# A change to a kernel

A Trainium2 kernel in raw Bass. Each change is traced through the code before it is run; then its result is given, and at the end why.

## The kernel

This version passes the check below. Parts that the changes do not touch are left out, as marked.

~~~python
from contextlib import ExitStack, contextmanager
import concourse.bass as bass
from concourse import mybir
F32 = mybir.dt.float32
F16 = mybir.dt.float16
BF16 = mybir.dt.bfloat16
I32 = mybir.dt.int32
ALU = mybir.AluOpType
ACT = mybir.ActivationFunctionType
AX = mybir.AxisListType
RMAX = bass.bass_isa.ReduceOp.max
P = 128
# ... lines 13 to 18 stand in the diff
CG = P // W
ROWS = CG * W
GB = ROWS // CG
BATCH = 7
# ... lines 23 to 25 left out
LEAK = 0.2
FAR = 1.0e6
def graph_layers(nc, x, src, dst, edge_type, W_msg, b_msg, edge_embed, W_ih, W_hh, b_ih, b_hh,
                 fc_weight, attn, eps, out):
    N, D = x.shape
# ... lines 31 to 33 left out
    NG = -(-E // (P * GROUP))
    TILES = NG * GROUP
    QN = QUAD * NODES
    NQ = -(-N // QN)
    NTL = NQ * QUAD
    SPANS = -(-N // P)
    NPAD = NTL * NODES
    MAXB = NG * SPANS
    KW = -(-(MAXB + 1) // P)
    GC = NG - 1
    CT = GC * GROUP
    CGN = CT // CG
    NBK = -(-CT // ROWS)
    CTX = NBK * P
    LO = P - NT
    HI = -(-N // LO)
    HW = HI * W
    PW = 3 * D + NT
    XROW = PW + 1
    WIDE = max(NPAD, NTL * D, HI * ROWS, 4 * CTX)
    assert CT == CGN * CG and CGN % 2 == 0 and (2 * CG) % RING == 0 and (2 * CG) % CB == 0
    assert N + P <= NPAD + 1 and HW <= 512 and PW <= 512 and NBK <= 16 and 3 * CTX <= NTL * D
    assert N * 2203 < 2 ** 24 and all(n * 2203 >> 18 == n // LO for n in range(N))
    rows = nc.dram_tensor("rows", [NPAD, 2 * D], F32).ap()
    parts = nc.dram_tensor("parts", [NPAD, 3 * D], BF16).ap()
    first_of = nc.dram_tensor("first_of", [1, P * KW], I32).ap()
# ... lines 60 to 65 stand in the diff
            return ctx.enter_context(nc.sbuf_tensor(name, shape, dt))
        def psum(name, shape, dt, ctx):
            return ctx.enter_context(nc.psum_tensor(name, shape, dt))
        def sem(name):
            return whole.enter_context(nc.semaphore(name))
        nodes = sb("nodes", [NODES, NTL, D], F32)
        work = sb("work", [P, WIDE], F32)
        sums = sb("sums", [P, max(NPAD, 4 * CTX)], F32)
        small_rows = sb("small_rows", [P, max(NPAD, HI * D)], F32)
        counts = small_rows[0:NT, :]
        src_tab = sb("src_tab", [P, TILES], I32)
        bodies_i = sb("bodies_i", [P, 1], I32)
        trips_i = sb("trips_i", [P, 1], I32)
        skip_i = sb("skip_i", [P, 1], I32)
        iota_f = sb("iota_f", [P, P], F32)
        ident = sb("ident", [P, P], F32)
        ident_b = sb("ident_b", [P, P], BF16)
# ... lines 83 to 94 left out
        dl = sb("dl", [P, GROUP], F32)
        idx = sb("idx", [P, NC, CHUNK], I32)
        chunk_begun = sem("chunk_begun")
        @contextmanager
        def every_body(eng):
            bodies = eng.value_load(bodies_i[0:1, 0:1], min_val=1, max_val=MAXB)
            with eng.Fori(0, bodies) as k:
                yield k
        def node_of(eng, k):
            return eng.value_load(first_of[:, bass.ds(k, 1)], min_val=0, max_val=N - 1)
        def column(eng, k):
            return eng.value_load(column_of[:, bass.ds(k, 1)], min_val=0, max_val=TILES - GROUP)
# ... lines 107 to 114 left out
        with ExitStack() as ph:
# ... lines 116 to 187 left out
            turned = sem("turned0")
# ... lines 189 to 209 left out
            with nc.Block() as block:
                @block.sync
                def _(sp):
# ... lines 213 to 230 left out
                    for tab_i, edges in ((dst_i, dst), (src_tab, src), (type_i, edge_type)):
# ... lines 232 to 235 left out
                        at = full * P * GROUP
# ... lines 237 to 260 left out
                def _(pool):
# ... lines 262 to 287 left out
                def _(act):
# ... lines 289 to 330 left out
                def _(pe):
                    def turn(what):
                        for b in range(NBK):
                            t = pe.transpose(in_banks(b), what[:, b, :], ident[0:ROWS, 0:ROWS])
                        t.then_inc(turned, 1)
# ... lines 336 to 349 left out
                    for g in range(GB):
                        mm = pe.matmul(small_ps[0:ROWS, 256 + g * NBK:256 + (g + 1) * NBK],
# ... lines 352 to 361 left out
                def _(dve):
# ... lines 363 to 525 left out
        with layer0 as ph:
# ... lines 527 to 529 left out
            now = sb("now", [P, 2, 3, CG], F32, ph)
# ... lines 531 to 543 left out
            at_now = sb("at_now", [P, 1], I32, ph)
# ... lines 545 to 560 left out
            body_in = sem("body_in")
            body_begun = sem("body_begun")
# ... lines 563 to 578 left out
            with nc.Block() as block:
                @block.sync
                def _(sp):
# ... lines 582 to 587 left out
                    body, bodies, tmp = (sp.alloc_register(f"{name}_left") for name in ("body", "bodies", "tmp"))
                    sp.reg_mov(body, sp.value_load(skip_i[0:1, 0:1], min_val=1, max_val=MAXB))
                    sp.reg_mov(bodies, sp.value_load(bodies_i[0:1, 0:1], min_val=1, max_val=MAXB))
                    with every_left(sp) as k:
                        at_body = sp.snap(body, min_val=0, max_val=P * KW - 1)
                        col = column(sp, at_body)
# ... lines 594 to 611 left out
                def _(pool):
                    pool.memset(nodes[:, ft:NTL, :], 0.0).then_inc(nodes_set, 1)
                    pool.memset(sums[:, 0:NPAD], 0.0).then_inc(zeroed0, 1)
                    pool.memset(counts[:, 0:NPAD], 0.0).then_inc(zeroed0, 1)
                    with every_left(pool) as k:
                        for c in range(NC):
                            pool.wait_ge(idx_in[c], 16 * k + 16)
                            pool.sem_inc(chunk_begun, 1)
                            for i in range(CHUNK):
                                pool.indirect_dma_start(
                                    got[:, c, i, :], None, x,
                                    bass.IndirectOffsetOnAxis(ap=idx[:, c, i:i + 1], axis=0)
                                ).then_inc(gathered[c], 16)
                @block.vector
                def _(dve):
# ... lines 627 to 639 left out
                    def base_of(g):
                        return dve.value_load(base_i[:].rearrange("o b g -> o (b g)")[:, bass.ds(g, 1)],
                                              min_val=0, max_val=N - 1)
                    def make_pair(k, first):
                        for h in range(2):
# ... lines 645 to 648 left out
                            at = None if first else base_of(g - 2)
# ... lines 650 to 682 left out
                    with every_left(dve) as k:
# ... lines 684 to 687 left out
                        at = dve.value_load(at_now[0:1, 0:1], min_val=0, max_val=N - 1)
# ... lines 689 to 711 left out
                def _(act):
# ... lines 713 to 746 left out
                def _(pe):
                    def apply(g, h, b0, b1):
                        for b in range(b0, b1):
                            mm = pe.matmul(span_ps[0:ROWS, h, 0:PW], cols_sb[:, h, b, :], x_parts[:, b, 0:PW],
# ... lines 751 to 791 left out
                    with every_left(pe) as k:
                        for c in range(NC):
# ... lines 794 to 797 left out
                            for i in range(CHUNK):
# ... lines 799 to 801 left out
                                mm = pe.matmul(sum_ps[:, 0:P], got[:, c, i, :], hot[:, c % 2, i, :],
                                               start=(n == 0), stop=(n == GROUP - 1))
                            mm.then_inc(summed, 1)
        with ExitStack() as ph:
            msg = sb("msg", [P, QN], F32, ph)
            r_s = sb("r_s", [P, QN], F32, ph)
# ... lines 808 to 827 left out
            with nc.Block() as block:
                @block.tensor
                def _(pe):
# ... lines 831 to 854 left out
                def _(act):
# ... lines 856 to 861 left out
                    with act.Fori(0, NQ) as q:
# ... lines 863 to 866 left out
                        act.activation(r_s[:], r_ps[:, 0:QN], ACT.Sigmoid, bias=brz[:, 0:1]).then_inc(r_done, 1)
                        act.wait_ge(gates, 3 * q + 6)
                        act.wait_ge(y_done, 4 * q + 4)
                        act.activation(z_s[:], z_ps[:, 0:QN], ACT.Sigmoid, bias=brz[:, 1:2]).then_inc(z_done, 1)
                        act.wait_ge(pre_done, 2 * q + 4)
                        act.activation(n_s[:], t_s[:], ACT.Tanh, bias=bih[:, 2:3]).then_inc(n_done, 1)
                @block.vector
                def _(dve):
                    dve.sem_inc(pre_done, 2)
                    dve.sem_inc(y_done, 4)
                    with dve.Fori(0, NQ) as q:
# ... lines 878 to 880 left out
                        dve.scalar_tensor_tensor(out=t_s[:], in0=h_ps[:, 0:QN], scalar=bhh[:, 2:3], in1=r_s[:],
                                                 op0=ALU.add, op1=ALU.mult).then_inc(pre_done, 1)
                        dve.wait_ge(pre_done, 2 * q + 3)
                        dve.tensor_tensor(t_s[:], t_s[:], i_ps[:, 0:QN], ALU.add).then_inc(pre_done, 1)
                        dve.wait_ge(n_done, q + 1)
                        dve.wait_ge(z_done, q + 2)
                        dve.tensor_tensor(d_s[:], work[:, cols], n_s[:], ALU.subtract).then_inc(y_done, 1)
                        dve.wait_ge(y_done, 4 * q + 5)
                        dve.tensor_tensor(d_s[:], d_s[:], z_s[:], ALU.mult).then_inc(y_done, 1)
                        dve.wait_ge(y_done, 4 * q + 6)
                        dve.tensor_tensor(d_s[:], d_s[:], n_s[:], ALU.add).then_inc(y_done, 1)
                        dve.wait_ge(y_done, 4 * q + 7)
                        dve.tensor_tensor(work[:, cols], work[:, cols], d_s[:], ALU.add).then_inc(y_done, 1)
        with ExitStack() as ph:
# ... lines 895 to 901 left out
            with nc.Block() as block:
                @block.tensor
                def _(pe):
                    for q in range(NQ):
                        pe.wait_ge(y_copied, q + 1)
                        for i in range(QUAD):
                            tile = q * QUAD + i
                            pe.matmul(deg_ps[:, tile:tile + 1], counts[:, tile * NODES:(tile + 1) * NODES],
                                      ones[0:NT, :], start=True, stop=True)
                            t = pe.transpose(y_ps[:, q % 2, i, :], work[:, tile * NODES:(tile + 1) * NODES], ident[:])
                        t.then_inc(y_turned, 1)
                @block.scalar
                def _(act):
                    act.sem_inc(y_copied, 2)
                    for q in range(NQ):
                        act.wait_ge(y_turned, q + 1)
                        act.copy(nodes[:, q * QUAD:(q + 1) * QUAD, :], y_ps[:, q % 2, :, :]).then_inc(y_copied, 1)
                    act.wait_ge(spread, 1)
                    act.activation(rstd[:], rstd[:], ACT.Sqrt).then_inc(spread, 1)
                @block.vector
                def _(dve):
                    for q in range(NQ):
                        dve.wait_ge(y_copied, q + 3)
                        if q:
                            dve.wait_ge(aggr_done, QUAD * q)
                        for i in range(QUAD):
                            dve.bn_stats(stats[:, i, :], nodes[:, q * QUAD + i, :]).then_inc(stats_done, 1)
                        for i in range(QUAD):
                            dve.wait_ge(stats_done, QUAD * q + i + 1)
                            dve.bn_aggr(moments[:, q * QUAD + i, :], stats[:, i, :]).then_inc(aggr_done, 1)
                    dve.wait_ge(aggr_done, NTL)
                    dve.tensor_scalar(rstd[:], moments[:, :, 1], LN_EPS, None, ALU.add).then_inc(spread, 1)
                    dve.tensor_scalar(rdeg[:], deg_ps[:, 0:NTL], 1.0, None, ALU.max).then_inc(stats_done, 1)
                    dve.wait_ge(stats_done, NTL + 1)
# ... lines 936 to 943 stand in the diff
                    for b in range(2):
                        quad(h, b)
            if NQ % 2:
                quad(NQ // 2, 0)
        proj = work[0:NODES, 0:NTL * D].rearrange("p (t f) -> p t f", f=D)
        with ExitStack() as ph:
# ... lines 950 to 955 stand in the diff
            f_turned = sem("f_turned")
            f_copied = sem("f_copied")
            p_done = sem("p_done")
            p_copied = sem("p_copied")
# ... lines 960 to 966 stand in the diff
            with nc.Block() as block:
# ... lines 968 to 973 stand in the diff
                                                  rstd[:, t:t + 1], ALU.subtract, ALU.mult).then_inc(normed, 1)
                        if q >= 2:
                            n = q - 2
                            b, pr = n % 2, proj[:, n * QUAD:(n + 1) * QUAD, :]
                            dve.wait_ge(p_copied, n + 3)
                            dve.tensor_tensor(rest[:, b, :, :], pr, split[:, b, :, 0, :], ALU.subtract
                                              ).then_inc(cut, 1)
                            dve.wait_ge(cut, 3 * n + 1)
                            dve.tensor_copy(split[:, b, :, 1, :], rest[:, b, :, :]).then_inc(cut, 1)
                            dve.wait_ge(cut, 3 * n + 2)
                            dve.tensor_tensor(split[:, b, :, 2, :], rest[:, b, :, :], split[:, b, :, 1, :],
                                              ALU.subtract).then_inc(cut, 1)
                @block.tensor
                def _(pe):
# ... lines 988 to 993 stand in the diff
                            t = pe.transpose(f_ps[:, b, i * NODES:(i + 1) * NODES],
                                             nodes[:, q * QUAD + i, :],
                                             ident[0:NODES, 0:NODES])
# ... lines 997 to 999 left out
                        for i in range(QUAD):
                            mm = pe.matmul(p_ps[:, b, i, :], f_s[:, b, i * NODES:(i + 1) * NODES], wT[:, 1, :],
                                           start=True, stop=True)
                        mm.then_inc(p_done, 1)
                @block.scalar
                def _(act):
                    act.sem_inc(f_copied, 2)
                    act.sem_inc(p_copied, 2)
                    def copy_quad(h, b):
                        q = h * 2 + b
                        act.wait_ge(f_turned, q + 1)
                        act.wait_ge(p_done, q + 1)
                        act.copy(f_s[:, b, :], f_ps[:, b, 0:QN]).then_inc(f_copied, 1)
                        act.wait_ge(p_done, q + 3)
                        act.copy(proj[:, bass.ds(q * QUAD, QUAD), :], p_ps[:, b, :, :])
# ... lines 1015 to 1024 stand in the diff
                        q = h * 2 + b
                        t = bass.ds(q * QUAD, QUAD)
                        sp.wait_ge(normed, QUAD * q + QUAD)
                        sp.dma_start(rows_q[:, t, D:2 * D], nodes[:, t, :]).then_inc(feat_out, 16)
                        sp.wait_ge(p_copied, q + 3)
                        sp.dma_start(rows_q[:, t, 0:D], proj[:, t, :]).then_inc(proj_out, 16)
# ... lines 1031 to 1252 stand in the diff
            m_turned = sem("m_turned")
            steps = sem("steps")
            spread = sem("spread1")
            finished = sem("finished")
# ... lines 1257 to 1259 left out
            HERE = NTL * 3 // 4 // QUAD * QUAD + QUAD if NQ > 4 else NTL
            def normalise(eng, tiles, done):
                for t in tiles:
                    eng.tensor_scalar(nodes[:, t, :], nodes[:, t, :], moments[:, t, 0:1], rstd[:, t:t + 1],
                                      ALU.subtract, ALU.mult).then_inc(done, 1)
            with nc.Block() as block:
                @block.tensor
                def _(pe):
                    for q in range(NQ):
                        if q >= 2:
                            pe.wait_ge(steps, S * (q - 2) + 2)
                        for i in range(QUAD):
                            tile = q * QUAD + i
                            t = pe.transpose(m_ps[:, q % 2, i, :], sums[:, tile * NODES:(tile + 1) * NODES], ident[:])
                        t.then_inc(m_turned, 1)
                @block.scalar
                def _(act):
                    act.wait_ge(spread, 1)
                    act.activation(rstd[:], rstd[:], ACT.Sqrt).then_inc(spread, 1)
                @block.vector
                def _(dve):
                    dve.sem_inc(steps, 1)
                    for q in range(NQ):
# ... lines 1283 to 1285 left out
                        dve.tensor_tensor(mean_s[:], m_ps[:, q % 2, :, :],
                                          rdeg[:, t].unsqueeze(2).to_broadcast([NODES, QUAD, D]), ALU.mult
                                          ).then_inc(steps, 1)
                        dve.wait_ge(steps, S * q + 2)
                        dve.scalar_tensor_tensor(out=nodes[:, t, :], in0=nodes[:, t, :], scalar=c_x[:],
                                                 in1=mean_s[:], op0=ALU.mult, op1=ALU.add).then_inc(steps, 1)
# ... lines 1292 to 1297 left out
                    dve.wait_ge(steps, S * NQ + 1)
                    dve.tensor_scalar(rstd[:], moments[:, :, 1], LN_EPS, None, ALU.add).then_inc(spread, 1)
# ... lines 1300 to 1302 left out
                    dve.sem_inc(spread, 1)
                    normalise(dve, range(0, HERE), finished)
                @block.gpsimd
                def _(pool):
                    pool.wait_ge(spread, 4)
                    normalise(pool, range(HERE, NTL), finished_pool)
                @block.sync
                def _(sp):
                    n = 0
                    starts = sorted(range(0, ft, 4), key=lambda t: t - (HERE if t >= HERE else 0))
                    for at in starts:
                        m = min(4, ft - at)
                        if at >= HERE:
                            sp.wait_ge(finished_pool, at - HERE + m)
                        else:
                            sp.wait_ge(finished, at + m)
                        sp.dma_start(out[at * NODES:(at + m) * NODES, :].rearrange("(t p) f -> p t f", p=NODES),
                                     nodes[:, at:at + m, :]).then_inc(stored, 16)
# ... lines 1321 to 1346 left out
~~~

## The check

Each version is built for the chip and then run in the instruction-level simulator with its race detector on. The run must end, and the outputs must be finite and agree with the reference within bounds. A version can fail by a data race, a semaphore race, a deadlock, NaN or inf, wrong values, a read of memory that it has not written, or a refusal by the build. The simulator fills memory that was never written with NaN and refuses most reads of bytes that still belong to an earlier tile.

## Change 1, to the kernel above

~~~diff
--- before.py
+++ after.py
@@ -13,6 +13,11 @@
 CHUNK = 7
 NC = 4
 GROUP = CHUNK * NC
+STEP = 4
+NS = GROUP // STEP
+EXPAND = 5
+TURN = 6
+HALF = 3
 NODES = P
 QUAD = 4
 W = 6
@@ -60,6 +65,8 @@
     column_of = nc.dram_tensor("column_of", [1, P * KW], I32).ap()
     first_row = nc.dram_tensor("first_row", [1, P * KW], F32).ap()
     dst_rows = nc.dram_tensor("dst_rows", [P, TILES], F32).ap()
+    NBT = -(-TILES // P)
+    dst_row = nc.dram_tensor("dst_row", [1, NBT * P * P], F32).ap()
     dst_left = nc.dram_tensor("dst_left", [TILES, P], F32).ap()
     with ExitStack() as whole:
         def sb(name, shape, dt, ctx=whole):
@@ -936,8 +943,6 @@
                     dve.reciprocal(rdeg[:], rdeg[:])
                     dve.wait_ge(spread, 2)
                     dve.reciprocal(rstd[:], rstd[:])
-        first_f = sb("first_f", [P, P * KW], F32)
-        dst_f = sb("dst_f", [P, TILES], F32)
         def each_quad(eng, quad):
             if NQ > 1:
                 with eng.Fori(0, NQ // 2) as h:
@@ -950,6 +955,14 @@
             f_s = sb("f_s", [P, 2, QN], F32, ph)
             rest = sb("rest", [NODES, 2, QUAD, D], F32, ph)
             split = sb("split", [NODES, 2, QUAD, 3, D], BF16, ph)
+            dst_f = sb("dst_f", [P, TILES], F32, ph)
+            d_row = sums[:, 0:NBT * P].rearrange("p (b e) -> p b e", e=P)
+            d_ps = psum("d_ps", [P, NBT, P], F32, ph)
+            d_in = sem("d_in")
+            d_turned = sem("d_turned")
+            d_copied = sem("d_copied")
+            d_out = sem("d_out")
+            full_b, last_m = TILES // P, TILES % P
             f_ps = psum("f_ps", [P, 2, 512], F32, ph)
             p_ps = psum("p_ps", [NODES, 2, QUAD, D], F32, ph)
             normed = sem("normed")
@@ -960,7 +973,6 @@
             cut = sem("cut")
             feat_out = sem("feat_out")
             proj_out = sem("proj_out")
-            first_in = sem("first_in")
             parts_out = [sem(f"parts_out{b}") for b in range(2)]
             rows_q = rows[0:NTL * NODES, :].rearrange("(t p) f -> p t f", p=NODES)
             parts_q = parts[0:NTL * NODES, :].rearrange("(t p) (s f) -> p t s f", p=NODES, s=3)
@@ -968,6 +980,12 @@
                 @block.vector
                 def _(dve):
                     for q in range(NQ + 2):
+                        if q == min(4, NQ):
+                            dve.wait_ge(d_turned, 1)
+                            if last_m:
+                                dve.tensor_copy(d_row[0:last_m, full_b, :], d_ps[0:last_m, full_b, :]
+                                                ).then_inc(d_copied, 1)
+                            dve.tensor_copy(d_row[:, 0:full_b, :], d_ps[:, 0:full_b, :]).then_inc(d_copied, 1)
                         if q < NQ:
                             for t in range(q * QUAD, (q + 1) * QUAD):
                                 dve.tensor_scalar(nodes[:, t, :], nodes[:, t, :], moments[:, t, 0:1],
@@ -988,6 +1006,12 @@
                     pe.sem_inc(p_done, 2)
                     for q in range(NQ):
                         b = q % 2
+                        if q == min(2, NQ - 1):
+                            pe.wait_ge(d_in, 16)
+                            for j in range(NBT):
+                                m = min(P, TILES - j * P)
+                                t = pe.transpose(d_ps[0:m, j, :], dst_f[:, j * P:j * P + m], ident[:])
+                            t.then_inc(d_turned, 1)
                         pe.wait_ge(normed, QUAD * q + QUAD)
                         pe.wait_ge(f_copied, q + 1)
                         for i in range(QUAD):
@@ -1015,10 +1039,19 @@
                         act.wait_ge(parts_out[b], 16 * h + 16)
                         act.copy(split[:, b, :, 0, :], p_ps[:, b, :, :]).then_inc(p_copied, 1)
                     each_quad(act, copy_quad)
+                @block.gpsimd
+                def _(pool):
+                    pool.wait_ge(d_copied, 1 + (last_m > 0))
+                    pool.dma_start(dst_row[:, 0:full_b * P * P].rearrange("o (b p e) -> p (o b) e", p=P, e=P),
+                                   d_row[:, 0:full_b, :]).then_inc(d_out, 16)
+                    if last_m:
+                        pool.dma_start(dst_row[:, full_b * P * P:full_b * P * P + last_m * P]
+                                       .rearrange("o (p e) -> (o p) e", e=P), d_row[0:last_m, full_b, :]
+                                       ).then_inc(d_out, 16)
+                    pool.wait_ge(d_out, 16 * (1 + (last_m > 0)))
                 @block.sync
                 def _(sp):
-                    sp.dma_start(first_f[:], first_row.to_broadcast([P, P * KW])).then_inc(first_in, 16)
-                    sp.dma_start(dst_f[:], dst_rows).then_inc(first_in, 16)
+                    sp.dma_start(dst_f[:], dst_rows).then_inc(d_in, 16)
                     for b in range(2):
                         sp.sem_inc(parts_out[b], 16)
                     def store_quad(h, b):
@@ -1031,222 +1064,283 @@
                         sp.wait_ge(cut, 3 * q + 3)
                         sp.dma_start(parts_q[:, t, :, :], split[:, b, :, :, :]).then_inc(parts_out[b], 16)
                     each_quad(sp, store_quad)
-                    sp.wait_ge(first_in, 32)
                     sp.wait_ge(feat_out, 16 * NQ)
                     sp.wait_ge(proj_out, 16 * NQ)
                     for b in range(2):
                         sp.wait_ge(parts_out[b], 16 * ((NQ + 1 - b) // 2) + 16)
         with ExitStack() as ph:
-            got = sb("got1", [P, NC, CHUNK, 2 * D], F32, ph)
-            hot = sb("hot1", [P, NC, CHUNK, P], BF16, ph)
-            hot_t = sb("hot_t", [P, 2, CHUNK, P], BF16, ph)
-            whot = sb("whot", [P, 2, CHUNK, P], F32, ph)
-            win_in = sb("win_in", [P, 3, D], BF16, ph)
-            win = sb("win", [P, 3, D], BF16, ph)
-            s_s = sb("s_s", [P, CHUNK, D], F32, ph)
-            l_s = sb("l_s", [P, CHUNK, D], F32, ph)
-            pr_s = sb("pr_s", [P, CHUNK, D], F32, ph)
-            q_s = sb("q_s", [P, NC, CHUNK], F32, ph)
-            e_s = sb("e_s", [P, NC, CHUNK], F32, ph)
-            gate_s = sb("gate_s", [P, NC, CHUNK], F32, ph)
-            eg_s = sb("eg_s", [P, NC, CHUNK], F32, ph)
-            w_s = sb("w_s", [P, NC, CHUNK], F32, ph)
-            hot_ps = psum("hot_ps", [P, 2, 1024], BF16, ph)
-            er_ps = psum("er_ps", [P, 2, 1024], F32, ph)
+            got = sb("got1", [P, NS, STEP, 2 * D], F32, ph)
+            whot = sb("whot", [P, NS, STEP, P], F32, ph)
+            hot_t = sb("hot_t", [P, NS, STEP * P], BF16, ph)
+            dst_b = work[:, 0:NS * STEP * P].rearrange("p (c e) -> p c e", c=NS)
+            apart1 = sb("apart1", [P, STEP * P], BF16, ph)
+            idx1 = sb("idx1", [P, NS, STEP], I32, ph)
+            win = sb("win", [P, 2, 3, D], BF16, ph)
+            dl_in = sb("dl_in", [P, GROUP], F32, ph)
+            first_dl = sb("first_dl", [P, 1], F32, ph)
+            first_t = sb("first_t", [P, 1], F32, ph)
+            at_now = sb("at_now1", [P, 1], I32, ph)
+            less = sb("less", [P, 1], F32, ph)
+            pos = sb("pos", [P, 1], F32, ph)
+            one1 = sb("one1", [P, 1], F32, ph)
+            l_s = sb("l_s", [P, STEP, D], F32, ph)
+            r_s = sb("r_s1", [P, STEP, D], F32, ph)
+            pr_s = sb("pr_s", [P, STEP, D], F32, ph)
+            q_s = sb("q_s", [P, NS, STEP], F32, ph)
+            e_s = sb("e_s", [P, NS, STEP], F32, ph)
+            gate_s = sb("gate_s", [P, NS, STEP], F32, ph)
+            eg_s = sb("eg_s", [P, NS, STEP], F32, ph)
+            w_s = sb("w_s", [P, NS, STEP], F32, ph)
+            er_ps = psum("er_ps", [P, NS, STEP * D], F32, ph)
             sum_ps = psum("sum_ps1", [P, 512], F32, ph)
-            idx_in = [sem(f"idx_in1_{c}") for c in range(NC)]
-            gathered = [sem(f"gathered1_{c}") for c in range(NC)]
-            win_loaded = sem("win_loaded")
-            win_copied = sem("win_copied")
-            dl_done = sem("dl_done1")
+            idx_in = [sem(f"idx_in1_{c}") for c in range(NS)]
+            gathered = [sem(f"gathered1_{c}") for c in range(NS)]
+            dst_in = [sem(f"dst_in1_{c}") for c in range(NS)]
+            first_in = sem("first_in")
+            body_in = sem("body_in1")
+            win_in = [sem(f"win_in{h}") for h in range(2)]
+            less_done = sem("less_done")
+            apart_done = sem("apart_done1")
             hot_done = sem("hot_done1")
-            turned = sem("turned")
-            hot_copied = sem("hot_copied")
             er_done = sem("er_done")
+            q_done = sem("q_done")
+            gate_done = sem("gate_done")
             s_done = sem("s_done")
-            q_done = sem("q_done")
+            leaked = sem("leaked")
             l_done = sem("l_done")
             e_done = sem("e_done")
-            gate_done = sem("gate_done")
             eg_done = sem("eg_done")
             w_done = sem("w_done")
+            dl_done = sem("dl_done1")
             whot_done = sem("whot_done")
             summed = sem("summed1")
             zeros_set = sem("zeros_set")
-            added = sem("added1")
+            added = [sem(f"added1_{h}") for h in range(2)]
+            body_begun = sem("body_begun1")
+            LATE = 2
             with nc.Block() as block:
                 @block.sync
                 def _(sp):
-                    sp.dma_start(win_in[:].rearrange("p s f -> p (s f)"), parts[bass.ds(node_of(sp, 0), P), :]
-                                 ).then_inc(win_loaded, 16)
-                    first_col = column(sp, 0)
-                    for c in range(NC):
-                        sp.dma_start(idx[:, c, :], src_tab[:, bass.ds(first_col + c * CHUNK, CHUNK)]
-                                     ).then_inc(idx_in[c], 16)
+                    def load_first(k):
+                        sp.dma_start(first_t[:], first_row[:, bass.ds(k, 1)].to_broadcast([P, 1])).then_inc(first_in, 16)
+                    def load_dst(c, col):
+                        sp.dma_start(dst_b[:, c, :],
+                                     dst_row[:, bass.ds(col * P + c * STEP * P, STEP * P)].to_broadcast([P, STEP * P])
+                                     ).then_inc(dst_in[c], 16)
+                    def load_idx(c, col):
+                        sp.dma_start(idx1[:, c, :], src_tab[:, bass.ds(col + c * STEP, STEP)]).then_inc(idx_in[c], 16)
+                    def load_window(h, at):
+                        sp.dma_start(win[:, h, :, :].rearrange("p s f -> p (s f)"), parts[bass.ds(at, P), :]
+                                     ).then_inc(win_in[h], 16)
+                    col = column(sp, 0)
+                    load_first(0)
+                    for c in range(NS):
+                        load_idx(c, col)
+                        load_dst(c, col)
+                    at_first = node_of(sp, 0)
+                    for h in range(2):
+                        load_window(h, at_first)
                     with every_body(sp) as k:
-                        at = node_of(sp, k + 1)
-                        col = column(sp, k + 1)
-                        sp.wait_ge(win_copied, k + 1)
-                        sp.dma_start(win_in[:].rearrange("p s f -> p (s f)"), parts[bass.ds(at, P), :]
-                                     ).then_inc(win_loaded, 16)
-                        for c in range(NC):
-                            sp.wait_ge(gathered[c], 16 * CHUNK * k + 16 * CHUNK)
-                            sp.dma_start(idx[:, c, :], src_tab[:, bass.ds(col + c * CHUNK, CHUNK)]
-                                         ).then_inc(idx_in[c], 16)
+                        sp.wait_ge(less_done, k + 1)
+                        sp.sem_inc(body_begun, 1)
+                        load_first(k + 1)
+                        col = column(sp, k)
+                        sp.wait_ge(dl_done, k + 1)
+                        sp.sem_inc(body_begun, 1)
+                        sp.dma_start(dl_in[:], dst_rows[:, bass.ds(col, GROUP)]).then_inc(body_in, 16)
+                        sp.dma_start(first_dl[:], first_row[:, bass.ds(k, 1)].to_broadcast([P, 1])).then_inc(body_in, 16)
+                        sp.dma_start(at_now[0:1, 0:1], first_of[:, bass.ds(k, 1)]).then_inc(body_in, 16)
+                        col_next = column(sp, k + 1)
+                        at_next = node_of(sp, k + 1)
+                        for c in range(NS):
+                            if c in (0, HALF + 1):
+                                sp.wait_ge(er_done, NS * k + (HALF if c == 0 else NS) + 1)
+                                sp.sem_inc(body_begun, 1)
+                                load_window(c > 0, at_next)
+                            sp.wait_ge(apart_done, NS * k + c + 1)
+                            sp.sem_inc(body_begun, 1)
+                            load_dst(c, col_next)
+                            sp.wait_ge(gathered[c], 16 * STEP * k + 16 * STEP)
+                            sp.sem_inc(body_begun, 1)
+                            load_idx(c, col_next)
+                        sp.sem_inc(body_begun, 1)
+                    bodies = sp.value_load(bodies_i[0:1, 0:1], min_val=1, max_val=MAXB)
+                    sp.wait_ge(first_in, bodies * 16 + 16)
+                    for h in range(2):
+                        sp.wait_ge(win_in[h], bodies * 16 + 16)
+                    for c in range(NS):
+                        sp.wait_ge(dst_in[c], bodies * 16 + 16)
+                        sp.wait_ge(idx_in[c], bodies * 16 + 16)
+                    sp.sem_inc(body_begun, 1)
                 @block.gpsimd
                 def _(pool):
                     with every_body(pool) as k:
-                        for c in range(NC):
+                        for c in range(NS):
                             pool.wait_ge(idx_in[c], 16 * k + 16)
                             pool.sem_inc(chunk_begun, 1)
-                            pool.wait_ge(summed, NC * k + c + 1)
+                            pool.wait_ge(summed, NS * k + c + 1)
                             pool.sem_inc(chunk_begun, 1)
-                            for i in range(CHUNK):
+                            for i in range(STEP):
                                 pool.indirect_dma_start(
                                     got[:, c, i, :], None, rows,
-                                    bass.IndirectOffsetOnAxis(ap=idx[:, c, i:i + 1], axis=0)
+                                    bass.IndirectOffsetOnAxis(ap=idx1[:, c, i:i + 1], axis=0)
                                 ).then_inc(gathered[c], 16)
+                            if c in (HALF - 1, NS - 2):
+                                pool.wait_ge(gathered[c], 16 * STEP * k + 16 * STEP)
+                                pool.sem_inc(chunk_begun, 1)
                 @block.vector
                 def _(dve):
-                    def relative(k, col):
-                        dve.tensor_scalar(dl[:], dst_f[:, bass.ds(col, GROUP)],
-                                          first_f[:, bass.ds(k, 1)], None, ALU.subtract).then_inc(dl_done, 1)
-                    def one_hot(c, k):
-                        dve.wait_ge(whot_done, NC * k + c + 1)
-                        dve.tensor_tensor(
-                            hot[:, c, :, :],
-                            iota_f[:].unsqueeze(1).to_broadcast([P, CHUNK, P]),
-                            dl[:, c * CHUNK:(c + 1) * CHUNK].unsqueeze(2).to_broadcast([P, CHUNK, P]),
-                            ALU.is_equal).then_inc(hot_done, 1)
-                    def add_body(at, k):
-                        dve.wait_ge(summed, NC * k + NC)
+                    def weigh(c, n):
+                        dve.wait_ge(w_done, n + 2)
+                        dve.wait_ge(summed, n + 1)
+                        for i in range(STEP):
+                            at = c * STEP + i
+                            m = dve.tensor_scalar(whot[:, c, i, :], iota_f[:], dl[:, at:at + 1], w_s[:, c, i:i + 1],
+                                                  ALU.is_equal, ALU.mult)
+                        m.then_inc(whot_done, 1)
+                    def add_half(h, at, k):
+                        dve.wait_ge(summed, NS * k + (NS if h else HALF))
+                        dve.wait_ge(added[1 - h], k + h)
                         dve.tensor_tensor(sums[:, bass.ds(at, P)], sums[:, bass.ds(at, P)],
-                                          sum_ps[:, 0:P], ALU.add).then_inc(added, 1)
-                    dve.memset(got[:, NC - 1, :, D:2 * D], 0.0).then_inc(zeros_set, 1)
-                    dve.memset(whot[:, 1, :, :], 0.0).then_inc(zeros_set, 1)
+                                          sum_ps[:, h * P:h * P + P], ALU.add).then_inc(added[h], 1)
+                    dve.memset(got[:, NS - LATE:NS, :, D:2 * D], 0.0).then_inc(zeros_set, 1)
+                    dve.memset(whot[:, NS - LATE:NS, :, :], 0.0).then_inc(zeros_set, 1)
                     dve.memset(sums[:, 0:NPAD], 0.0).then_inc(zeros_set, 1)
-                    relative(0, column(dve, 0))
+                    dve.memset(w_s[:, NS - 1, :], 0.0).then_inc(zeros_set, 1)
+                    dve.memset(one1[:], 1.0).then_inc(zeros_set, 1)
+                    dve.tensor_tensor_reduce(pr_s[:, 0, :], ident[:], iota_f[:], -1.0, 0.0,
+                                             ALU.mult, ALU.add, pos[:]).then_inc(zeros_set, 1)
+                    dve.memset(dl[:], -1.0).then_inc(dl_done, 1)
+                    dve.wait_ge(zeros_set, 6)
                     dve.wait_ge(dl_done, 1)
-                    one_hot(0, 0)
-                    one_hot(1, 0)
-                    one_hot(2, 0)
-                    dve.wait_ge(zeros_set, 3)
-                    dve.sem_inc(q_done, 2)
-                    before = dve.alloc_register("before")
+                    dve.sem_inc(w_done, 1)
+                    dve.sem_inc(whot_done, 1)
+                    dve.sem_inc(l_done, LATE)
+                    before, now = dve.alloc_register("before"), dve.alloc_register("now")
                     dve.reg_mov(before, 0)
+                    dve.reg_mov(now, 0)
                     with every_body(dve) as k:
-                        for c in range(NC):
-                            n = NC * k + c
+                        for c in range(NS):
+                            n = NS * k + c
                             el = got[:, c, :, 0:D]
-                            er = er_ps[:, c % 2, 0:CHUNK * D].rearrange("p (i f) -> p i f", f=D)
-                            dve.wait_ge(gathered[c], 16 * CHUNK * k + 16 * CHUNK)
-                            dve.wait_ge(er_done, n + NC + 1)
-                            dve.tensor_tensor(s_s[:], el, er, ALU.add).then_inc(s_done, 1)
-                            for i in range(CHUNK):
+                            er = er_ps[:, c, :].rearrange("p (i f) -> p i f", f=D)
+                            dve.wait_ge(gathered[c], 16 * STEP * k + 16 * STEP)
+                            dve.wait_ge(er_done, n + 2)
+                            for i in range(STEP):
                                 mm = dve.tensor_tensor_reduce(pr_s[:, i, :], el[:, i, :], er[:, i, :], 1.0, 0.0,
                                                               ALU.mult, ALU.add, q_s[:, c, i:i + 1])
                             mm.then_inc(q_done, 1)
-                            dve.wait_ge(s_done, n + 1)
-                            dve.scalar_tensor_tensor(out=l_s[:], in0=s_s[:], scalar=LEAK, in1=s_s[:],
-                                                     op0=ALU.mult, op1=ALU.max).then_inc(l_done, 1)
+                            dve.wait_ge(q_done, n + 1)
+                            dve.tensor_tensor(er, el, er, ALU.add).then_inc(s_done, 1)
                             if c == 1:
-                                col = column(dve, k + 1)
-                                dve.wait_ge(hot_done, NC * k + NC)
-                                relative(k + 1, col)
+                                dve.wait_ge(body_in, 48 * k + 48)
+                                dve.wait_ge(whot_done, n + 1)
+                                dve.sem_inc(body_begun, 1)
+                                dve.reg_mov(now, dve.value_load(at_now[0:1, 0:1], min_val=0, max_val=N - 1))
+                                dve.tensor_scalar(dl[:], dl_in[:], first_dl[:], None, ALU.subtract
+                                                  ).then_inc(dl_done, 1)
                                 dve.wait_ge(dl_done, k + 2)
-                            one_hot((c + 3) % NC, k + (c + 3) // NC)
-                            dve.wait_ge(l_done, n + 1)
-                            for i in range(CHUNK):
+                            weigh((c - 1) % NS, n - 1)
+                            if c == 1:
+                                add_half(0, dve.snap(before, min_val=0, max_val=N - 1), k)
+                            if c == HALF + 1:
+                                add_half(1, dve.snap(before, min_val=0, max_val=N - 1), k)
+                                dve.reg_mov(before, now)
+                            dve.wait_ge(leaked, n + 1)
+                            dve.tensor_tensor(l_s[:], r_s[:], er, ALU.max).then_inc(l_done, 1)
+                            dve.wait_ge(l_done, n + 1 + LATE)
+                            for i in range(STEP):
                                 mm = dve.tensor_tensor_reduce(l_s[:, i, :], l_s[:, i, :], a_all[:], 1.0, 0.0,
                                                               ALU.mult, ALU.add, e_s[:, c, i:i + 1])
                             mm.then_inc(e_done, 1)
-                            if c == 0:
-                                add_body(dve.snap(before, min_val=0, max_val=N - 1), k)
-                                dve.reg_mov(before, node_of(dve, k))
                             dve.wait_ge(gate_done, n + 1)
                             dve.wait_ge(e_done, n + 1)
                             dve.tensor_tensor(eg_s[:, c, :], e_s[:, c, :], gate_s[:, c, :], ALU.mult
                                               ).then_inc(eg_done, 1)
-                    add_body(dve.snap(before, min_val=0, max_val=N - 1),
-                             dve.value_load(bodies_i[0:1, 0:1], min_val=1, max_val=MAXB))
+                    bodies = dve.value_load(bodies_i[0:1, 0:1], min_val=1, max_val=MAXB)
+                    weigh(NS - 1, bodies * NS - 1)
+                    for h in range(2):
+                        add_half(h, dve.snap(before, min_val=0, max_val=N - 1), bodies)
                 @block.scalar
                 def _(act):
-                    def copy_hot(c, k):
-                        n = NC * k + c
-                        act.wait_ge(turned, n + 1)
-                        act.wait_ge(er_done, n + NC - 1)
-                        act.copy(hot_t[:, c % 2, :, :],
-                                 hot_ps[:, c % 2, 0:CHUNK * P].rearrange("p (i e) -> p i e", e=P)
-                                 ).then_inc(hot_copied, 1)
-                    def copy_window(k):
-                        act.wait_ge(win_loaded, 16 * k + 16)
-                        act.wait_ge(er_done, NC * k + NC)
-                        act.copy(win[:], win_in[:]).then_inc(win_copied, 1)
-                    act.sem_inc(hot_copied, 2)
-                    act.sem_inc(whot_done, NC)
-                    copy_window(0)
-                    copy_hot(0, 0)
-                    copy_hot(1, 0)
+                    def match(c, k):
+                        m = NS * k + c
+                        act.wait_ge(dst_in[c], 16 * k + 16)
+                        act.wait_ge(less_done, k + 1)
+                        act.wait_ge(hot_done, m + 1)
+                        act.activation(apart1[:], dst_b[:, c, :], ACT.Abs, bias=less[:]).then_inc(apart_done, 1)
+                        act.wait_ge(apart_done, m + 1)
+                        act.wait_ge(er_done, m - TURN + 1)
+                        act.activation(hot_t[:, c, :], apart1[:], ACT.Relu, scale=-1.0, bias=one1[:]
+                                       ).then_inc(hot_done, 1)
+                    def offset(k):
+                        act.wait_ge(first_in, 16 * k + 16)
+                        act.wait_ge(apart_done, NS * k)
+                        act.activation(less[:], first_t[:], ACT.Identity, scale=-1.0, bias=pos[:]).then_inc(less_done, 1)
+                    act.sem_inc(hot_done, 1)
+                    act.wait_ge(zeros_set, 6)
+                    act.wait_ge(first_in, 16)
+                    act.activation(less[:], first_t[:], ACT.Identity, scale=-1.0, bias=pos[:]).then_inc(less_done, 1)
+                    for c in range(TURN):
+                        act.wait_ge(dst_in[c], 16)
+                        act.wait_ge(less_done, 1)
+                        act.wait_ge(hot_done, c + 1)
+                        act.activation(apart1[:], dst_b[:, c, :], ACT.Abs, bias=less[:]).then_inc(apart_done, 1)
+                        act.wait_ge(apart_done, c + 1)
+                        act.activation(hot_t[:, c, :], apart1[:], ACT.Relu, scale=-1.0, bias=one1[:]
+                                       ).then_inc(hot_done, 1)
                     with every_body(act) as k:
-                        for c in range(NC):
-                            n = NC * k + c
-                            act.wait_ge(q_done, n + 3)
+                        for c in range(NS):
+                            n = NS * k + c
+                            act.wait_ge(q_done, n + 1)
                             act.activation(gate_s[:, c, :], q_s[:, c, :], ACT.Sigmoid).then_inc(gate_done, 1)
-                            copy_hot((c + 2) % NC, k + (c + 2) // NC)
+                            act.wait_ge(s_done, n + 1)
+                            act.activation(r_s[:], er_ps[:, c, :].rearrange("p (i f) -> p i f", f=D), ACT.Copy,
+                                           scale=LEAK).then_inc(leaked, 1)
+                            if c == 1:
+                                offset(k + 1)
+                            match((c + TURN) % NS, k + (c + TURN) // NS)
                             act.wait_ge(eg_done, n + 1)
                             act.activation(w_s[:, c, :], eg_s[:, c, :], ACT.Sigmoid).then_inc(w_done, 1)
-                            act.wait_ge(w_done, n + 1)
-                            act.wait_ge(summed, n + NC - 1)
-                            for i in range(CHUNK):
-                                m = act.activation(whot[:, c % 2, i, :], hot[:, c, i, :], ACT.Copy,
-                                                   scale=w_s[:, c, i:i + 1])
-                            m.then_inc(whot_done, 1)
-                            if c == NC - 2:
-                                copy_window(k + 1)
                 @block.tensor
                 def _(pe):
-                    def turn(c, k):
-                        n = NC * k + c
-                        pe.wait_ge(hot_done, n + 1)
-                        pe.wait_ge(hot_copied, n + 1)
-                        for i in range(CHUNK):
-                            t = pe.transpose(hot_ps[:, c % 2, i * P:(i + 1) * P], hot[:, c, i, :], ident_b[:])
-                        t.then_inc(turned, 1)
-                    def sum_rows(c):
-                        for i in range(CHUNK):
-                            mm = pe.matmul(sum_ps[:, 0:P], got[:, c, i, D:2 * D], whot[:, c % 2, i, :],
-                                           start=(c == 0 and i == 0), stop=(c == NC - 1 and i == CHUNK - 1))
+                    def expand(c, k):
+                        m = NS * k + c
+                        if c in (0, HALF):
+                            pe.wait_ge(win_in[c > 0], 16 * k + 16)
+                        pe.wait_ge(hot_done, m + 2)
+                        for i in range(STEP):
+                            for part in range(3):
+                                mm = pe.matmul(er_ps[:, c, i * D:(i + 1) * D], hot_t[:, c, i * P:(i + 1) * P],
+                                               win[:, int(c >= HALF), part, :], start=(part == 0), stop=(part == 2))
+                        mm.then_inc(er_done, 1)
+                    def sum_rows(c, n):
+                        pe.wait_ge(whot_done, n + 3)
+                        for i in range(STEP):
+                            h = int(c >= HALF)
+                            mm = pe.matmul(sum_ps[:, h * P:h * P + P], got[:, c, i, D:2 * D], whot[:, c, i, :],
+                                           start=(c in (0, HALF) and i == 0),
+                                           stop=(c in (HALF - 1, NS - 1) and i == STEP - 1))
                         mm.then_inc(summed, 1)
-                    pe.sem_inc(er_done, NC)
-                    pe.sem_inc(summed, NC - 1)
-                    def expand(c, k):
-                        n = NC * k + c
-                        if c == 0:
-                            pe.wait_ge(win_copied, k + 1)
-                        pe.wait_ge(hot_copied, n + 3)
-                        pe.wait_ge(q_done, n + 1)
-                        for i in range(CHUNK):
-                            for part in range(3):
-                                mm = pe.matmul(er_ps[:, c % 2, i * D:(i + 1) * D], hot_t[:, c % 2, i, :],
-                                               win[:, part, :], start=(part == 0), stop=(part == 2))
-                        mm.then_inc(er_done, 1)
-                    turn(0, 0)
-                    turn(1, 0)
-                    pe.wait_ge(zeros_set, 3)
-                    pe.matmul(sum_ps[:, 0:P], got[:, NC - 1, 0, D:2 * D], whot[:, 1, 0, :], start=True, stop=False)
-                    expand(0, 0)
+                    pe.sem_inc(er_done, 1)
+                    pe.sem_inc(summed, NS - LATE)
+                    pe.wait_ge(zeros_set, 6)
+                    for h in range(2):
+                        pe.matmul(sum_ps[:, h * P:h * P + P], got[:, NS - LATE, 0, D:2 * D],
+                                  whot[:, NS - LATE, 0, :], start=True, stop=(h == 0))
+                    for c in range(EXPAND):
+                        expand(c, 0)
                     with every_body(pe) as k:
-                        for c in range(NC):
-                            n = NC * k + c
-                            expand((c + 1) % NC, k + (c + 1) // NC)
-                            turn((c + 2) % NC, k + (c + 2) // NC)
-                            if c == 1:
-                                pe.wait_ge(added, k + 1)
-                            pe.wait_ge(whot_done, n + NC)
-                            sum_rows((c - 1) % NC)
+                        for c in range(NS):
+                            n = NS * k + c
+                            if c in (LATE, LATE + HALF):
+                                pe.wait_ge(added[c > LATE], k + 1)
+                            sum_rows((c - LATE) % NS, n - LATE)
+                            pe.wait_ge(l_done, n + 1)
+                            expand((c + EXPAND) % NS, k + (c + EXPAND) // NS)
                     bodies = pe.value_load(bodies_i[0:1, 0:1], min_val=1, max_val=MAXB)
-                    pe.wait_ge(whot_done, bodies * NC + NC)
-                    sum_rows(NC - 1)
+                    for c in range(NS - LATE, NS):
+                        sum_rows(c, bodies * NS - NS + c)
         with ExitStack() as ph:
             mean_s = sb("mean_s", [NODES, QUAD, D], F32, ph)
             m_ps = psum("m_ps", [NODES, 2, QUAD, D], F32, ph)
~~~

### Trace

1. Hunks in order.
   - New constants: STEP=4, NS=28//4=7, EXPAND=5, TURN=6, HALF=3.
   - New DRAM tensor `dst_row`.
   - `first_f` and the old `dst_f` are removed.
   - Projection phase gains `dst_f`, `d_row` (in `sums`), `d_ps`, `d_in`, `d_turned`, `d_copied`, `d_out`, and a gpsimd block storing `dst_row`.
   - Edge phase is rewritten: 7 chunks of 4 tiles, `hot_t` from ScalarE Abs/Relu, `er_ps` [P,7,4*D], one `sum_ps` holding two halves in columns 0:P and P:2P, `added[0..1]`, `win` of two slots, and new loads of `dst_b`, `dl_in`, `first_dl`, `at_now`.

2. Does `dst_row` hold the right numbers in time? `dst_f` is loaded (`d_in` 16) and transposed in blocks of 128 tiles. It is copied after `d_turned` 1 and stored after `d_copied` reaches 1 or 2. Partition p of block b holds tile b*128+p, and the pattern `(b p e)` puts it at tile*P+e, which `load_dst` reads at `col*P + c*STEP*P`. Pool waits on `d_out` before the block ends. PE reaches its transposes at q=2 and VectorE waits for them only at q=4, so neither blocks the other. `sums` is cleared again later. This closes.

3. PSUM space in the edge phase. D=128 fits `PW = 3*D+NT <= 512`. `er_ps` is 7 x 2048 bytes, which is seven banks, and `sum_ps` is [P,512] F32, one bank. That makes eight, the full PSUM, so both halves of `sum_ps` share one bank. In the projection phase `f_ps` and `p_ps` take four banks, and `d_ps` fits while NBT is at most 16; TILES is not printed.

4. Is the one-hot correct? `pos` is the sum of ident*iota scaled by -1, so -p. `less` = -first - p. `apart1` = |dst - first - p|, and Relu(1 - apart) is 1 only at equality. BF16 keeps 0 and 1 exact, and larger distances stay at least 1. The first `less` waits for `zeros_set` 6. `offset(k+1)` waits for `apart_done` 7k+7, reached by `match` of m=7k+6 at c=0. The values hold.

5. `hot_t` and `er_ps` slots. `match` m waits for `er_done` m-5; its slot's last reader was expand m-7, which brings `er_done` to m-5. `expand(c+5)` at trip n writes bank (n-2)%7 after `l_done` n+1; the max for n-2 brings `l_done` to n+1, since the initial increment is 2. ScalarE reads the bank after `s_done` n+1, and VectorE returns only after `leaked` n+1. The in-place add has one PSUM input and writes fp32. No bank of `er_ps` has two engines at once.

6. Windows and SP. SP reloads half 0 after `er_done` 7k+4 (expand 7k+2), and half 1 after 7k+8 (expand 7k+6). Expand waits at c=0 and c=3. Body k, c=4 of SP needs expand(6,k), which PE issues at n=7k+1, needing `weigh(6)` from VectorE c=0. VectorE needs `gathered[0]` of body k, whose indices SP loaded in body k-1. No cycle appears. `first_in` and `body_in` carry at most one round at a time.

7. `whot`, `got`, `dl`. `weigh(c,n)` waits for `summed` n+1, exactly the sum of n-7 (sum of n gives n+8). Pool for chunk c waits for `summed` 7k+c+1, the same slot's previous sum. Chunks 5 and 6 start zeroed under `zeros_set`. `dl` for body k is written at c=1, before `weigh(0)`; `weigh(6)` of the old body ran at c=0. `dl_done` starts at 1 and reaches k+2. These close.

8. Accumulation in `sum_ps`. Half 0 is opened at chunk 0 and closed at chunk 2, then half 1 opens at chunk 3. The groups never interleave, so the bits cleared by half 1's start belong to a finished group, whose data stay. The initial matmuls write zeros into both halves, half 1 last, and sums 5 and 6 of the pretended body add onto it. Arithmetic is sound.

9. Who reads the bank meanwhile? `add_half(0, ..., k)` waits for `summed` 7k+HALF, chunk 2 of body k-1, plus `added[1]` k. Chunks 3 to 6 write columns P:2P of the same bank and give `summed` 7k+4 to 7k+7. Does anything else order VectorE at c=1 after sums 5 and 6 (PE trips 7k and 7k+1)? `er_done` 7k+3 is expand 7k+1, issued by PE at trip 7k-4. `gathered[1]` implies only `summed` 7k+2. `weigh(0,7k)` waits for `summed` 7k+1. `body_in` goes back to SP body k-1, whose largest sum is 7k, through pool's chunk 6. None reaches 7k+7.

10. The reverse side: PE waits for `added[0]` only at c=2, before writing half 0 again, and for `added[1]` only at c=5. So sums 0 to 2 in half 0 are likewise unordered with `add_half(1)` at c=4, which asks for 7k+7 only.

11. Is it only a formal gap? After the loop with B bodies, `weigh(NS - 1, bodies * NS - 1)` lifts `whot_done` to 7B+2, and exactly that releases PE's final `sum_rows(6)`, four fp32 matmuls into half 1. VectorE's next instruction is `add_half(0)`, whose waits (`summed` 7B+3, `added[1]` B) were met long before. PE writes and VectorE reads the bank together, in all quadrants. The Trainium skill's PSUM page says two engines on one bank and quadrant collide even at disjoint columns, and that the hardware does not arbitrate. The removed code waited for all of `summed` before `add_body` and held PE on `added`, so this sharing is new.

12. Forecast: steps 2 to 8 leave values, counts and slots intact. The fault is the unordered access of PE and VectorE to the single `sum_ps` bank, possible in the loop and nearly certain at the tail. Byte ranges are disjoint, so a checker looking only at bytes would let it through; counted per bank it is a conflict.

Verdict before the run: it fails with a data race (chance of passing: 42 in 100).

### Result

The version failed with a data race.

~~~text
PsumBankConflict: PSUM bank conflict (core 0): DVE READ(sum_ps1) and the earlier PE WRITE(sum_ps1) both use PSUM bank 7, partitions 0-31, and nothing orders them: the earlier instruction is PE instruction #6498 and engine DVE is only synchronized with PE instructions through #6442.
Prior Instruction I-4327 :  PE Matmult out=[dt.float32@sum_ps1_set+128:[[512, 128], [1, 128]]] in=[dt.float32@whot_set+3456:[[3584, 128], [1, 128]], dt.float32@got1_set+7040:[[7168, 128], [1, 128]]] start_tensor_calc=False stop_tensor_calc=True tile_size=(128, 128) tile_position=(0, 0)  update:S[summed1]++1
Current Instruction I-3800 : DVE TensorTensor out=[dt.float32@sums_set:R[DVE_tmp_3803][[6656, 128], [1, 128]]] in=[dt.float32@sums_set:R[DVE_tmp_3803][[6656, 128], [1, 128]], dt.float32@sum_ps1_set:[[512, 128], [1, 128]]] op=AluOpType.add  update:S[added1_0]++1
~~~

## Trying a fix

Steps 9 to 11 found this fault. The message's PE write at `sum_ps1_set+128` is chunk 6 (`whot_set+3456`) in half 1; the DVE read at offset 0, updating `added1_0`, is `add_half(0)`, synchronized only through #6442, before #6498. A repair must alternate filling and reading of the one bank, in both directions.

~~~diff
--- before.py
+++ after.py
@@ -1201,5 +1201,5 @@
                     def add_half(h, at, k):
                         dve.wait_ge(summed, NS * k + (NS if h else HALF))
-                        dve.wait_ge(added[1 - h], k + h)
+                        dve.wait_ge(added[1 - h], k)
                         dve.tensor_tensor(sums[:, bass.ds(at, P)], sums[:, bass.ds(at, P)],
                                           sum_ps[:, h * P:h * P + P], ALU.add).then_inc(added[h], 1)
@@ -1243,7 +1243,7 @@
                             weigh((c - 1) % NS, n - 1)
                             if c == 1:
-                                add_half(0, dve.snap(before, min_val=0, max_val=N - 1), k)
+                                add_half(1, dve.snap(before, min_val=0, max_val=N - 1), k)
                             if c == HALF + 1:
-                                add_half(1, dve.snap(before, min_val=0, max_val=N - 1), k)
+                                add_half(0, dve.snap(now, min_val=0, max_val=N - 1), k + 1)
                                 dve.reg_mov(before, now)
                             dve.wait_ge(leaked, n + 1)
@@ -1260,6 +1260,5 @@
                     bodies = dve.value_load(bodies_i[0:1, 0:1], min_val=1, max_val=MAXB)
                     weigh(NS - 1, bodies * NS - 1)
-                    for h in range(2):
-                        add_half(h, dve.snap(before, min_val=0, max_val=N - 1), bodies)
+                    add_half(1, dve.snap(before, min_val=0, max_val=N - 1), bodies)
                 @block.scalar
                 def _(act):
@@ -1335,5 +1334,5 @@
                             n = NS * k + c
                             if c in (LATE, LATE + HALF):
-                                pe.wait_ge(added[c > LATE], k + 1)
+                                pe.wait_ge(added[c == LATE], k + 1)
                             sum_rows((c - LATE) % NS, n - LATE)
                             pe.wait_ge(l_done, n + 1)
~~~

Half 1 of the previous body is added at c=1 after `summed` 7k+7, and PE waits for `added[1]` before chunk 0. Half 0 of the current body is added at c=4 after 7k+10, and PE waits for `added[0]` before chunk 3. Each needed `weigh` precedes its add, so no cycle appears. Each add waits for count k or k+1 of the other half, already issued. The risks are the moved base `now` and a fault hidden so far. Chance of passing: 84 in 100.

The patched version passed the check.

The run confirms that the alternating order passes; it was not run on a chip. The patch cures the fault: half 1 is read before chunk 0 and half 0 before chunk 3, with PE held both times. It keeps the two halves, but gives up filling one while VectorE adds the other, which one bank does not allow. The starting matmul into half 0 now feeds no add, since chunk 0 restarts that half before its first read.

## Why change 1 failed

The deciding rule, in the message and the Trainium skill's PSUM page, is that two engines may not use one bank and quadrant at once, disjoint columns included. Before the change `add_body` waited for the whole body's `summed`, and `added` held PE before the next. A chip would be harmed when the accesses overlap: that page gives `PSUM_COLLISION` and mostly wrong reads (not run).

The trace in hindsight. The forecast was right. Step 9 decided it, by asking what orders VectorE at c=1 after sums 5 and 6; step 11 followed the gap to the tail. The message names neither place, but its distance of 56 PE instructions fits the first body. There the initial `sem_inc` of 5 already meets `summed` 3, VectorE's latest tie is `er_done` 3, the end of `expand(1)`, and 36 + 4 + 12 + 4 = 56 matmuls follow up to chunk 6's last. From chunk 2's last matmul the distance would be 64 in a later body and 52 at the tail. Step 12's doubt that "a checker looking only at bytes would let it through" is settled: the check counts by bank. Step 3's D=128, not printed in the kernel, fits the message's row of 7168, which is 28 × 256. The `NBT` bound there and the earlier use of `sums` in step 2 rest on left-out lines. The second pair, in step 10, was not reported; the patched version orders it too, as PE waits for `added[1]` before chunk 0.

To carry over. When an accumulator is split into column halves of one PSUM bank on the same partitions, check that each access by another engine waits for every matmul already released into that bank, and that PE is held from that bank, on those quadrants, until the access is done.
